# A change to a kernel

A Trainium2 kernel in Tile. Each change is traced through the code before it is run; then its result is given, and at the end why.

## The inputs

The reference program's inputs, by name, type and shape:

~~~text
L0_attn_a_x: float32 [8, 512, 128]
L0_attn_a_W_in: float32 [128, 128]
L0_attn_a_Kx: float32 [64, 1, 3]
L0_attn_a_Kz: float32 [64, 1, 3]
L0_attn_a_W_xproj: float32 [24, 64]
L0_attn_a_W_dt: float32 [64, 8]
L0_attn_a_b_dt: float32 [64]
L0_attn_a_A_log: float32 [64, 8]
L0_attn_a_D: float32 [64]
L0_attn_a_W_out: float32 [128, 128]
L0_attn_b_Wq: float32 [128, 128]
L0_attn_b_bq: float32 [128]
L0_attn_b_Wk: float32 [128, 128]
L0_attn_b_bk: float32 [128]
L0_attn_b_Wv: float32 [128, 128]
L0_attn_b_bv: float32 [128]
L0_attn_b_Wo: float32 [128, 128]
L0_attn_b_bo: float32 [128]
L0_ffn_w_router: float32 [128, 8]
L0_ffn_w_gating: float32 [128, 8]
L0_ffn_w_gate: float32 [8, 128, 512]
L0_ffn_w_up: float32 [8, 128, 512]
L0_ffn_w_down: float32 [8, 512, 128]
~~~

## The kernel

This version passes the check below. Parts that the changes do not touch are left out, as marked.

~~~python
from contextlib import ExitStack
import concourse.bass as bass
import concourse.tile as tile
from concourse import mybir
from concourse._compat import with_exitstack
from concourse.masks import make_identity
F32 = mybir.dt.float32
F32R = mybir.dt.float32r
BF16 = mybir.dt.bfloat16
I32 = mybir.dt.int32
AF = mybir.ActivationFunctionType
ALU = mybir.AluOpType
AX = mybir.AxisListType
PSUM = bass.MemoryType.PSUM
DRAM = bass.MemoryType.DRAM
P = 128
B, L, DIM = 8, 512, 128
NT = L // P
HALF = L // 2
INNER, DSTATE, DTRANK = 64, 8, 8
NSTEP = DSTATE // 2
NE, FF = 8, 512
NFC = FF // P
HEADS, HD = 16, 8
NPAIR = HEADS // 2
CHUNK, LEFT = 10, 25
NEG_INF = -1e30
EPS = 1e-5
V_BIAS = 2.0
NQS = 3
# ... lines 31 to 40 stand in the diff
LEAD = 1.0
LN_E_1 = 0.541324854612918
QTILES = [(0, 110), (110, 100), (210, 100), (310, 100), (410, 102)]
# ... lines 44 to 50 stand in the diff
A_PBC = A_CONV + 3
A_ALOG = A_PBC + 32
A_BDT = A_ALOG + NSTEP
A_D = A_BDT + 1
A_WOUT = A_D + 1
A_COLS = A_WOUT + 2 * P
# ... lines 57 to 70 left out
TABLES = {AF.Silu: (18,), AF.Exp: (0, 6), AF.Ln: (6,), AF.Tanh: (0, 18)}
INF = float("inf")
LAGS = {"T": 0.2, "A": 0.15, "V": 0.15, "P": 0.08}
# ... lines 74 to 76 left out
EDGE = 0.1
FIRST = 0.6
LATE = 0.3
SIDE = 0.6
# ... lines 81 to 87 stand in the diff
    n = 1
    for d in ap.shape[1:]:
        n *= d
    return n
class Clock:
    def __init__(self):
        self.end = dict.fromkeys("TAVPS", 0.6)
# ... lines 95 to 177 left out
    def run(self, key, name, out, args, kw, after, wait):
        c = self.cost(key, name, out, args, kw)
        start = max(self.end[key] + wait, after, self.now if key == "T" else self.based(key))
# ... lines 181 to 187 left out
        self.end[key] = start + c
        if key == "S":
            start = max(start, self.now)
            row = out.shape[-1]
            rows = out.shape[0] * size(out) // row
# ... lines 193 to 198 left out
class Engine:
    def __init__(self, real, key, clock):
        self.real, self.key, self.clock = real, key, clock
        self.last = None
    def __getattr__(self, name):
        f = getattr(self.real, name)
        def call(*args, after=0.0, **kw):
# ... lines 206 to 211 left out
            return self.clock.run(self.key, name, out, args, kw, after, wait)
        return call
class Lanes:
    def __init__(self, clock):
        self.clock = clock
        self.lanes = []
        self.urgent = []
# ... lines 219 to 221 left out
    def are_free(self, what, n=1):
        free = self.free[what]
        return len(free) >= n and max(free[:n]) <= self.clock.now
    def take(self, what, n=1):
        while not self.are_free(what, n):
            yield lambda: self.are_free(what, n)
# ... lines 228 to 235 stand in the diff
    def start(self, lane):
        c = self.clock
        need, ready = lane[1:3]
        if callable(need):
            return 0.0 if need() else INF
        if need == "T":
            return c.now if c.based("T", ready) + (0.0 if lane in self.urgent else SIDE) <= c.now else INF
        return min((max(c.end[key], c.based(key, ready)) for key in need), default=0.0)
    def tick(self):
        c = self.clock
        any_ = False
        while True:
            c.now = max(c.now, c.end["T"])
            first, best = c.now + AHEAD, None
# ... lines 250 to 256 stand in the diff
                return any_
            any_ = True
            lanes, lane = best
            was = c.hop, c.base
            c.base, c.hop = lane[2], {}
            try:
                r = next(lane[0])
                need, other = r if isinstance(r, tuple) else (r, 0.0)
                lane[1], lane[2] = need, ({**c.base[0], **c.hop}, other if c.hop else max(c.base[1], other))
            except StopIteration:
                lanes.remove(lane)
            finally:
                c.hop, c.base = was
    def idle(self):
        if not self.tick():
            self.clock.now += 0.03
@with_exitstack
def block_kernel(ctx: ExitStack, tc: tile.TileContext, x, pack_a, pack_b, pack_c, w_qkv, mask, mask_t, w_o,
                 w_gate, w_up, w_down, out):
    nc = tc.nc
    clock = Clock()
    lanes = Lanes(clock)
    pe = Engine(nc.tensor, "T", clock)
# ... lines 280 to 282 left out
    sp = Engine(nc.sync, "S", clock)
    const = ctx.enter_context(tc.tile_pool(name="const", bufs=1))
    dram = ctx.enter_context(tc.tile_pool(name="dram", bufs=1, space=DRAM))
    lnp = ctx.enter_context(tc.tile_pool(name="lnp", bufs=LNB))
    fp = ctx.enter_context(tc.tile_pool(name="fp", bufs=2))
    qp = ctx.enter_context(tc.tile_pool(name="qp", bufs=1))
    ps = ctx.enter_context(tc.tile_pool(name="ps", bufs=8, space=PSUM))
    mctx = ExitStack()
    msb = mctx.enter_context(tc.tile_pool(name="m_sb", bufs=2))
    lanes.pool("bank", 8)
    held = {"experts": 0, "others": 0}
# ... lines 294 to 298 left out
    def quicker(n, bias):
        v = max(clock.end["V"], clock.based("V")) + n / 960
        p = max(clock.end["P"], clock.based("P")) + n / 450
        return dve if v + bias < p else pool
    def either(n):
        a = max(clock.end["A"], clock.based("A")) + n / 1200
        v = max(clock.end["V"], clock.based("V")) + n / 960
        return dve.tensor_copy if v < a else act.copy
# ... lines 307 to 316 left out
    def side(shape, name):
        return (yield from sides((shape, name)))[0]
    def freed(t, who="others"):
        held[who] -= 1
        lanes.give("bank", t + TO_PE)
        return t
# ... lines 323 to 346 left out
    pa = msb.tile([P, A_COLS], F32, name="pa", bufs=1)
# ... lines 348 to 351 left out
    sp.dma_start(out=pb, in_=pack_b)
    maskt = const.tile([QMAX, LEFT + QMAX], F32, name="maskt")
    sp.dma_start(out=maskt, in_=mask)
    ident = const.tile([P, P], F32, name="ident")
# ... lines 356 to 363 left out
    def matmul3(dst, w, v, start=True, stop=True, after=0.0):
        pe.matmul(dst, w[0], v[0], start=start, stop=False, after=after)
        pe.matmul(dst, w[0], v[1], start=False, stop=False)
        return pe.matmul(dst, w[1], v[0], start=False, stop=stop)
    half_power = const.tile([P, NT], F32, name="half_power")
    nc.gpsimd.memset(half_power, -0.5)
    def layernorm(xc, tag, nt=NT):
        yield from lanes.take("ln")
        st = lnp.tile([P, NT, 6], F32, tag="ln_st", name=f"st_{tag}")
# ... lines 373 to 404 left out
    def normalised(xc, tag, halves, nt=NT, give=True):
# ... lines 406 to 409 left out
        tp = yield from side([P, L], f"tp_{tag}")
# ... lines 411 to 415 left out
        tp = tp[:, : nt * P]
        act.copy(hi, tp)
        yield "V"
        freed(dve.tensor_tensor(lo, tp, hi.bitcast(F32), ALU.subtract))
        yield "T"
        return hi, lo
    def table(name, number):
        if clock.table != number:
            nc.scalar.preload_act_table_set(name)
            clock.table = number
            clock.end["A"] = max(clock.end["A"], clock.now) + 1.28
    def mamba_consts(sb, mc):
        table("natural_log_exp_and_others", 6)
        route_consts()
        yield "A", pa_there
        mc["win"] = yield from split_const(pa[:, A_WIN : A_WIN + P], P, "win", sb)
        yield "T", pc_there
        wp = yield from side([P, P], "wdt_ps")
        pe.matmul(wp, pc[:, 0:P], pc[:, P : 2 * P], start=True, stop=True)
        wdt = sb.tile([P, P], F32, name="wdt", bufs=1)
# ... lines 436 to 441 stand in the diff
        yield "A"
        act.activation(sp_, alog, AF.Abs)
        act.activation(sp_, sp_, AF.Exp, scale=-1.0)
        act.activation(sp_, sp_, AF.Ln, bias=1.0)
        yield "V"
        dve.scalar_tensor_tensor(sp_, alog, 0.0, sp_, ALU.max, ALU.add)
        dve.tensor_scalar(nega, sp_, 1e-4, -1.0, ALU.add, ALU.mult)
        yield "A"
        cap = sb.tile([P, NSTEP], F32, name="cap", bufs=1)
# ... lines 451 to 453 left out
        mc["nega"], mc["cap"] = nega, cap
        wxz = sb.tile([P, P], F32, name="wxz", bufs=1)
        act.activation(wxz[:INNER], pa[:INNER, A_WOUT : A_WOUT + P], AF.Copy, scale=pa[:INNER, A_D : A_D + 1])
        mc["wxz"] = wxz, act.copy(wxz[INNER:], pa[INNER:, A_WOUT + P : A_WOUT + 2 * P])
    handed = {}
    first = lambda gen: lanes.hurry(gen, FIRST)
    second = lambda gen: lanes.hurry(gen, SECOND)
    def mamba_front(b, sb, consts, xc):
        kc = [pa[:, A_CONV + j : A_CONV + j + 1] for j in range(3)]
        bdt = pa[:, A_BDT : A_BDT + 1]
        def halves():
            return [sb.tile([P, L], F32R, tag=f"xt{i}", name=f"mxt{b}_{i}", bufs=1) for i in range(2)]
        xt = yield from normalised(xc, f"m{b}", halves)
        yield lambda: "win" in consts
        h = yield from side([P, L], f"mh{b}")
        matmul3(h, consts["win"], xt)
        if b == 0:
            first_halves(sb, consts, h)
            return
        yield "A"
# ... lines 474 to 476 left out
        dve.scalar_tensor_tensor(v[:, 1:], h[:, : L - 1], kc[0], v[:, 1:], ALU.mult, ALU.add)
        yield "V"
        freed(dve.scalar_tensor_tensor(v[:, : L - 1], h[:, 1:], kc[2], v[:, : L - 1], ALU.mult, ALU.add))
        yield lambda: b < 2 or (b - 2, 1) in done
        xb = sb.tile([P, L], F32, tag="xb", name=f"mxb{b}")
        zb = sb.tile([P, L], F32, tag="zb", name=f"mzb{b}")
        act.activation(xb[0:INNER, :], v[0:INNER, :], AF.Silu)
# ... lines 484 to 508 stand in the diff
            freed(dve.tensor_scalar(
                delta[:, h * L // 2 : (h + 1) * L // 2], pde[h], bdt, LN_E_1, ALU.add, ALU.min
            ))
        yield "A"
# ... lines 513 to 531 stand in the diff
            a, z = max(cs.start, 1), min(cs.stop, L - 1)
            yield "A"
            table("silu_and_others", 18)
            act.activation(v[:, cs], h[:, cs], AF.Copy, scale=kc[1])
            yield "V"
            dve.scalar_tensor_tensor(
                v[:, a : cs.stop], h[:, a - 1 : cs.stop - 1], kc[0], v[:, a : cs.stop], ALU.mult, ALU.add
            )
            yield "V"
            e = dve.scalar_tensor_tensor(
                v[:, cs.start : z], h[:, cs.start + 1 : z + 1], kc[2], v[:, cs.start : z], ALU.mult, ALU.add
            )
            if c:
                freed(e)
# ... lines 546 to 596 stand in the diff
                yield "A", delta_there
                nega, cap = consts["nega"], consts["cap"]
                table("natural_log_exp_and_others", 6)
                act.activation(delta[:, cs], delta[:, cs], AF.Exp)
                act.activation(delta[:, cs], delta[:, cs], AF.Ln, bias=1.0)
                for p in range(2):
                    yield "A"
                    dec = sb.tile([P, 2, HALF], F32, tag="dec", name=f"mdec0_{c}_{p}", bufs=5)
                    for i in range(2):
                        decs["t", p, i] = act.activation(
                            dec[:, i], delta[:, cs], AF.Exp, scale=nega[:, 2 * p + i : 2 * p + i + 1]
                        )
                    decs[p] = dec
                if c:
                    table("exp_and_others", 0)
                for p in range(2):
                    dec = decs[p]
                    for i in range(2):
                        yield "V", decs["t", p, i]
                        n = 2 * p + i
# ... lines 617 to 634 stand in the diff
            ops = yield from sides(*(([P, DIM], f"mo0_{2 * c + t}") for t in range(2)))
            tiles = [slice(cs.start + t * P, cs.start + t * P + P) for t in range(2)]
            for t, ts_ in enumerate(tiles):
# ... lines 638 to 649 stand in the diff
                        pe.matmul(
                            ops[t], cx[:, i, t * P : (t + 1) * P], pa[:, A_WOUT : A_WOUT + P],
                            start=False, stop=(p == i == 1),
                        )
            yield "V", xo[1]
            part = xo[0][:, 2 * c : 2 * c + 2]
            for t in range(2):
                e = freed(dve.tensor_tensor(part[:, t], part[:, t], ops[t], ALU.add))
            if c:
                yield "S"
                done[0, 1] = sp.dma_start(out=xs[0, 1].rearrange("(t p) d -> p t d", p=P), in_=xo[0])
            add[c](ffn_prep(0, 0, (part, e), 2 * c, 2))
# ... lines 662 to 691 stand in the diff
            nega, cap = consts["nega"], consts["cap"]
            table("natural_log_exp_and_others", 6)
            for i in range(NSTEP):
                decs[i] = delta if i == NSTEP - 1 else sb.tile([P, L], F32, tag="dec", name=f"mdec{b}_{i}", bufs=5)
# ... lines 696 to 727 stand in the diff
        ops = yield from side([P, NT, DIM], f"mo{b}")
        for t in range(NT):
            ts_ = slice(t * P, (t + 1) * P)
            pe.matmul(ops[:, t, :], zb[:, ts_], consts["wxz"][0], start=True, stop=False)
            pe.matmul(ops[:, t, :], acc[:, ts_], pa[:, A_WOUT : A_WOUT + P], start=False, stop=True)
        yield "V", there
        freed(dve.tensor_tensor(xo, xo, ops, ALU.add))
        yield "S"
        store_x(b, 1, xo)
    wgt = {}
    for nm in "gud":
        for e in range(NE):
            wgt[nm, e] = [const.tile([P, FF], F32R, name=f"w{nm}{e}_{i}") for i in range(2)]
    def ffn_weights(sb):
        todo = [(e, nm, src) for e in range(NE) for nm, src in (("g", w_gate), ("u", w_up), ("d", w_down))]
        stages = {}
        def load(i):
            e, nm, src = todo[i]
            t = qp.tile([P, FF], F32, tag=("t0", "t1", "rest")[i % 3], name=f"stage{nm}{e}")
            if nm == "d":
                end = sp.dma_start(
# ... lines 749 to 751 left out
            else:
                end = sp.dma_start(out=t, in_=src[e])
# ... lines 754 to 762 left out
        for i, (e, nm, _) in enumerate(todo):
# ... lines 764 to 780 left out
    ready = {}
    def ffn_prep(k, b, xc, t0=0, nt=NT):
        nm = f"f{k}_{b}_{t0}"
        cols = slice(t0 * P, (t0 + nt) * P)
        def halves():
            if t0 == 0:
                ready[k, b] = [fp.tile([P, L], F32R, tag=f"xt{i}", name=f"xt{i}_{nm}") for i in range(2)], 0
# ... lines 788 to 792 left out
        ready[k, b] = ready[k, b][0], cols.stop
# ... lines 794 to 828 left out
        pool.tensor_tensor(cw, prv[:, :, 0], prv[:, :, 1], ALU.mult)
        yield "V"
        dve.tensor_reduce(s4, cw, AX.X, ALU.add)
        pool.tensor_tensor(z, s8v[:, :, 0], s8v[:, :, 1], ALU.mult)
        pool.tensor_scalar(z, z, 1e-9, 1.0, ALU.mult, ALU.mult)
# ... lines 834 to 838 left out
        pool.tensor_tensor(cw, cw, s4[:, :, None].to_broadcast([P, nt, NE]), ALU.mult)
        yield "T"
        cps = yield from side([NT * NE, P], f"cps_{nm}")
        n = nt * NE
        pe.transpose(cps[:n], cw.rearrange("p t e -> p (t e)"), ident)
        yield "V"
        cwt = fp.tile([NT * NE, P], F32, tag="cwt", name=f"cwt_{nm}")
        freed(dve.tensor_copy(cwt[:n], cps[:n]))
        yield "S"
# ... lines 848 to 856 stand in the diff
    def ffn_finish(k, b, acc):
        xo, there = yield from load_x(b, 2 * k + 1, f"fo{k}_{b}")
        yield "T", there
        tp = yield from side([P, NT, DIM], f"yp{k}_{b}")
        for t in range(NT):
            pe.transpose(tp[:, t, :], acc[:, t * P : (t + 1) * P], ident)
        yield "V"
        freed(dve.tensor_tensor(xo, xo, tp, ALU.add))
        yield "S"
        store_x(b, 2 * k + 2, xo)
    def ffn_stream():
        pending = []
        spread = []
        state = {}
        ends = {}
        def passes(k, b):
            whole = slice(0, L)
            if k or b:
                return [(e, whole) for e in range(NE)]
            parts = [(e, slice(c * HALF, c * HALF + HALF)) for c in range(2) for e in range(SPLIT)]
            return parts + [(e, whole) for e in range(SPLIT, NE)]
        def weighted(k, b, e, cs, y, there):
# ... lines 879 to 884 left out
            if e == 0:
                left[0] -= 1
                if cs.start == 0:
                    state["acc", k, b] = fp.tile([P, L], F32, tag="acc", name=f"acc{k}_{b}", bufs=2)
                freed(dve.tensor_tensor(state["acc", k, b][:, cs], y, cwb, ALU.mult), "experts")
                spread.pop(0)
                return
            acc = state["acc", k, b][:, cs]
# ... lines 893 to 899 left out
        def spreads():
            for k in range(2):
                for b in range(B):
                    todo = passes(k, b)
                    for i, (e, cs) in enumerate(todo):
                        at = k * B + b + (i * NFC + NFC - 1) / (len(todo) * NFC)
                        yield lambda: ("cw", k, b) in done and done["cw", k, b][2] >= cs.stop
                        yield lambda: pos[0] >= at and len(spread) < 2
                        cwd, there, _ = done["cw", k, b]
# ... lines 909 to 916 left out
        def can(f, hs, sure=0.0):
            return len(hs) > 2 and clock.there(hs[2] + sure) and (f > 0 or bank("experts", MOST + 1))
        def downs():
            while len(pending) > SHALLOW:
                f, hs = pending[0][4:]
# ... lines 922 to 965 left out
        for k in range(2):
            for b in range(B):
                todo = passes(k, b)
                for n, (e, cs) in enumerate(todo):
# ... lines 970 to 976 left out
                    for f in range(NFC):
# ... lines 978 to 985 left out
                        hs = [
# ... lines 987 to 1000 left out
        while pending:
            f, hs = pending[0][4:]
# ... lines 1003 to 1006 left out
    def attention_consts():
        raw = qp.tile([P, 3, P], F32, tag="rest", name="wqkv")
        there = sp.dma_start(out=raw, in_=w_qkv) + 1.5
        yield "A", there
        consts = []
# ... lines 1012 to 1017 left out
    def attention_prep(b, consts):
# ... lines 1019 to 1023 left out
        for m, (bcol, order) in enumerate(((B_BQ, Q_PIECES), (B_BK, K_PIECES))):
# ... lines 1025 to 1028 left out
            qd = dram.tile([2, len(order), P // 2, L], BF16, tag=f"qd{m}", name=f"aqd{b}_{m}", bufs=2)
# ... lines 1030 to 1039 left out
            rest = qp.tile([P, L], F32, tag="rest", name=f"arest{b}_{m}")
# ... lines 1041 to 1056 left out
        vf = qp.tile([P, L], F32, tag="rest", name=f"avf{b}")
        freed(act.activation(vf, vp, AF.Identity, bias=pb[:, B_BV : B_BV + 1]))
# ... lines 1059 to 1063 left out
        vs = qp.tile([P, NT, P], F32, tag="rest", name=f"avs{b}")
        freed(act.copy(vs, vt))
        yield "S"
        vd = dram.tile([L, P], F32, tag="vd", name=f"avd{b}", bufs=2)
        e = sp.dma_start(out=vd.rearrange("(t p) d -> p t d", p=P), in_=vs)
        heads[b] = stacks[0], stacks[1], vd, e + 3.0
    def attention_preps():
        yield lambda: "weights" in done
        consts = yield from attention_consts()
        for b in range(B):
            yield lambda: (b, 2) in done and (b < 2 or ("heads", b - 2) in done)
            yield from attention_prep(b, consts)
    steps = [(b, t) for b in range(B) for t in range(len(QTILES))]
    units = [(b, t, i) for b, t in steps for i in range(2)]
    def attention(sb):
        loaded, v_there, maxima_of, scored, maxed, pts, outs, masked = {}, {}, {}, {}, {}, {}, {}, {}
        maskk = sb.tile([KMAX, QMAX + QSTEP], F32, name="maskk")
        maskk_there = sp.dma_start(out=maskk, in_=mask_t)
        wo = sb.tile([P, P], F32, name="wo")
        wo_there = sp.dma_start(out=wo, in_=w_o)
# ... lines 1084 to 1089 stand in the diff
        def constants():
# ... lines 1091 to 1097 stand in the diff
        def window(t):
            q0, nq = QTILES[t]
            k0 = max(0, q0 - LEFT)
            return q0, nq, k0, q0 + nq - k0
        def load(s):
            b, t = steps[s]
            q0, nq, k0, nk = window(t)
            qd, kd, _, there = heads[b]
            yield "S", there
# ... lines 1107 to 1114 stand in the diff
            _, _, k0, nk = window(t)
            _, _, vd, there = heads[b]
            yield "S", there
            vr = sb.tile([KMAX, 4, 4, HD], F32, tag="vr", name=f"avr{s}", bufs=1)
            e = sp.dma_start(out=vr[:nk].rearrange("p i j d -> p (i j d)"), in_=vd[k0 : k0 + nk, :])
# ... lines 1120 to 1123 left out
            dve.tensor_copy(places(vtiles[s % 2])[:nk, :, :, :HD], vr[:nk])
            v_there[s] = clock.end["V"] + LAGS["V"]
        def scores(u):
            b, t, i = units[u]
            s = u // 2
            q0, nq, k0, nk = window(t)
            qs, ks, there = loaded[s]
            yield "T", there
            both = yield from sides(*(([QMAX, 4, KMAX], f"as{u}_{h}") for h in range(2)))
            for j in range(4):
# ... lines 1134 to 1140 stand in the diff
                maxima_of[s] = sb.tile([QMAX, HEADS], F32, tag="mx", name=f"amx{s}", bufs=2)
            off = LEFT if t == 0 else 0
            for h in range(2):
                yield "V"
                for j in range(4):
                    n = NPAIR * h + 4 * i + j
                    rest = sb.tile([QMAX, KMAX], F32, tag="masked", name=f"amasked{u}_{h}_{j}", bufs=2)
                    e = dve.tensor_tensor_reduce(
                        rest[:nq, :nk], both[h][:nq, j, :nk], maskt[:nq, off : off + nk],
                        -1.0, 3e38, ALU.add, ALU.min, maxima_of[s][:nq, n : n + 1],
                    )
                freed(e)
            scored[u] = e
        def maxima(s):
            t = steps[s][1]
# ... lines 1156 to 1178 stand in the diff
        def weights(u):
            b, t, i = units[u]
            s = u // 2
            q0, nq, k0, nk = window(t)
            qs, ks, _ = loaded[s]
            yield "T", maxed[s]
            yield from lanes.take("pt", 2)
            both = yield from sides(*(([KMAX, 4 * QMAX], f"aw{u}_{h}") for h in range(2)))
            both = [w[:nk, : 4 * nq].rearrange("k (j q) -> k j q", j=4) for w in both]
            for j in range(4):
                for h in range(2):
                    n = NPAIR * h + 4 * i + j
                    pe.matmul(both[h][:, j, :], ks[:, n, :nk], qs[:, n, :nq], start=True, stop=True)
            steps_done["w"] = s if i else s - 1
            for h in range(2):
                yield "V"
                pt = sb.tile([KMAX, 4 * QMAX], F32, tag="pt", name=f"apt{u}_{h}", bufs=NPT)
                pt = pt[:nk, : 4 * nq].rearrange("k (j q) -> k j q", j=4)
                k = QMAX if t else 0
                there = freed(dve.tensor_tensor(
# ... lines 1199 to 1209 left out
        def values(s):
            b, t = steps[s]
            q0, nq, _, nk = window(t)
# ... lines 1213 to 1237 left out
        def joined(b, od):
# ... lines 1239 to 1242 left out
            rows = od.rearrange("(r s d) a q -> a s r d q", s=2, d=HD)
# ... lines 1244 to 1262 left out
            ops = yield from side([P, NT, DIM], f"aout{b}")
            for tt in range(NT):
# ... lines 1265 to 1267 left out
            freed(dve.tensor_tensor(xo, xo, ops, ALU.add))
            yield "P"
            pool.tensor_tensor(xo, xo, pb[:, None, B_BO : B_BO + P].to_broadcast([P, NT, DIM]), ALU.add)
            yield "S"
# ... lines 1272 to 1277 left out
                yield from load(s)
        def all_value_loads():
            for s in range(len(steps)):
                yield lambda: steps[s][0] in heads and s in loaded
# ... lines 1282 to 1288 stand in the diff
            for s in range(len(steps)):
                yield lambda: 2 * s + 1 in scored
                yield from maxima(s)
        def all_weights():
            for u in range(n):
                yield lambda: u // 2 in maxed
# ... lines 1295 to 1297 left out
                yield lambda: len(masked.get(s, ())) == 4
                yield from exponentials(s)
        def all_values():
            for s in range(len(steps)):
# ... lines 1302 to 1309 stand in the diff
        lanes.add(all_weights())
        lanes.add(all_maxima())
        lanes.add(all_loads())
        lanes.add(all_value_loads())
        lanes.add(all_scores())
    ctx.enter_context(tc.manual_schedule())
# ... lines 1316 to 1323 stand in the diff
                    yield lambda: ("front", b - 1) in done
                yield from mamba_front(b, sb, mc, xc)
# ... lines 1326 to 1333 stand in the diff
        clock.hold = INF
# ... lines 1335 to 1345 stand in the diff
            lanes.idle() if next(stream) else lanes.tick()
    with ExitStack() as actx:
        attention(actx.enter_context(tc.tile_pool(name="a_sb", bufs=1)))
        for waits in stream:
            lanes.idle() if waits else lanes.tick()
        while lanes.lanes or lanes.urgent:
            lanes.idle()
def layout(i):
# ... lines 1354 to 1357 left out
    pa = np.zeros((P, A_COLS), f)
    pa[:, A_WIN : A_WIN + P] = i["attn_a_W_in"].T
    pa[:INNER, A_CONV : A_CONV + 3] = i["attn_a_Kx"][:, 0, :]
    pa[INNER:, A_CONV : A_CONV + 3] = i["attn_a_Kz"][:, 0, :]
    w = i["attn_a_W_xproj"]
    pa[:INNER, A_PBC : A_PBC + 2 * DSTATE] = w[DTRANK:].T
# ... lines 1364 to 1378 left out
    rows = np.arange(P).reshape(2, NPAIR, HD).transpose(0, 2, 1).reshape(P)
# ... lines 1380 to 1393 left out
def build(arrays):
    import concourse.bacc as bacc
    nc = bacc.Bacc("TRN2", target_bir_lowering=False, num_devices=1)
    args = [
        nc.dram_tensor(name, a.shape, mybir.dt.from_np(a.dtype), kind="ExternalInput").ap()
        for name, a in arrays.items()
    ]
    args.append(nc.dram_tensor("out", (B, L, DIM), F32, kind="ExternalOutput").ap())
# ... lines 1402 to 1411 left out
~~~

## The check

Each version is built for the chip and then run in the instruction-level simulator with its race detector on. The run must end, and the outputs must be finite and agree with the reference within bounds. A version can fail by a data race, a semaphore race, a deadlock, NaN or inf, wrong values, a read of memory that it has not written, or a refusal by the build. The simulator fills memory that was never written with NaN and refuses most reads of bytes that still belong to an earlier tile. Tile gives a tile its slot at its first write; tiles of one tag take their slots in the order in which the code first writes them, while other ready work may be reordered; a deadlock over slots is found when the kernel is built.

## Change 1, to the kernel above

~~~diff
--- before.py
+++ after.py
@@ -31,10 +31,7 @@
 HI_BIAS = 0.7
 P_BIAS = 0.6
 W_BIAS = 0.6
-M_BIAS = 1.0
-M0_BIAS = 0.0
 N_BIAS = 0.6
-PACE = 2.8
 QRANK = 0
 FRANK = 2
 JRANK = 0
@@ -44,7 +41,9 @@
 QMAX = 110
 QSTEP = 102
 KMAX = 127
-KROWS = 8 * HD + 3
+QROWS = 8 * HD + 1
+KROWS = QROWS + 3
+MROWS = 5 * HEADS
 VPLACE = P + 2 * HD
 A_WIN = 0
 A_CONV = A_WIN + P
@@ -81,7 +80,10 @@
 MOST = 6
 OTHERS = 4
 SECOND = 0.1
-SOON = 2
+PRESS = 0.3
+MAMBA_DUE = 1.0
+PREP_DUE = 0.5
+ATT_LEAD = 2.0
 EARLY = 5
 SPLIT = 4
 def size(ap):
@@ -228,8 +230,8 @@
         del self.free[what][:n]
     def give(self, what, t):
         self.free[what].append(t)
-    def add(self, gen, rank=1, ready=0.0):
-        self.lanes.append([gen, "", ({}, ready), rank])
+    def add(self, gen, rank=1, ready=0.0, due=None):
+        self.lanes.append([gen, "", ({}, ready), rank, due])
         self.lanes.sort(key=lambda lane: lane[3])
     def hurry(self, gen, edge=EDGE):
         self.urgent.append([gen, "", ({}, 0.0), edge])
@@ -250,7 +252,10 @@
             for lanes in (self.urgent, self.lanes):
                 for lane in lanes:
                     s = self.start(lane)
-                    edge = lane[3] if lanes is self.urgent else 0.0
+                    if lanes is self.urgent:
+                        edge = lane[3]
+                    else:
+                        edge = PRESS if lane[4] and lane[4]() else 0.0
                     if s <= c.now + max(AHEAD, edge) and s - edge < first:
                         first, best = s - edge, (lanes, lane)
             if best is None:
@@ -436,6 +441,22 @@
         yield "V"
         freed(dve.tensor_copy(wdt, wp))
         mc["wdt"] = wdt
+        wbc = sb.tile([P, P], F32, name="wbc", bufs=1)
+        pick = sb.tile([P, L], F32, tag="dec", name="pick", bufs=5)[:, : 2 * DSTATE]
+        yield "V"
+        dve.tensor_copy(
+            wbc.rearrange("p (c n) -> p c n", c=4), pa[:, None, A_PBC : A_PBC + 32].to_broadcast([P, 4, 32])
+        )
+        mc["wbc"] = wbc
+        dve.tensor_tensor(pick, ident[:, : 2 * DSTATE], ident[:, 32 : 32 + 2 * DSTATE], ALU.add)
+        yield "P"
+        sel = sb.tile([P, 2 * NSTEP, 2, INNER], F32R, name="sel", bufs=1)
+        for m in range(2):
+            rows = pick[:, m * DSTATE : m * DSTATE + DSTATE].rearrange("p (s i) -> p i s", s=2)
+            pool.tensor_copy(
+                sel[:, m * NSTEP : m * NSTEP + NSTEP], rows[:, :, :, None].to_broadcast([P, NSTEP, 2, INNER])
+            )
+        mc["sel"] = sel.rearrange("p n s c -> p n (s c)")
         nega = sb.tile([P, NSTEP], F32, name="nega", bufs=1)
         alog = pa[:, A_ALOG : A_ALOG + NSTEP]
         sp_ = sb.tile([P, NSTEP], F32, tag="sp_a", name="sp_a", bufs=1)
@@ -484,25 +505,12 @@
         there = clock.end["A"] + LAGS["A"]
         act.activation(xb[INNER:P, :], v[0:INNER, :], AF.Silu)
         there2 = clock.end["A"] + LAGS["A"]
-        yield "T", there
-        pbc = yield from side([P, P], f"mbc{b}")
-        for t in range(NT):
-            pe.matmul(
-                pbc[32 * t : 32 * t + 32], pa[0:INNER, A_PBC : A_PBC + 32], xb[0:INNER, t * P : (t + 1) * P],
-                start=True, stop=True,
-            )
         yield "T", there2
         pde = yield from sides(*(([P, L // 2], f"mde{b}_{h}") for h in range(2)))
         for h in range(2):
             hs = slice(INNER * h, INNER * h + INNER)
             pe.matmul(pde[h], consts["wdt"][hs], xb[hs, h * L // 2 : (h + 1) * L // 2], start=True, stop=True)
-        yield "A"
-        bct = sb.tile([P, P], F32, tag="bct", name=f"mbct{b}", bufs=1)
-        freed(act.activation(bct, pbc, AF.Tanh))
-        act.activation(zb, v, AF.Silu)
-        yield "S"
-        bcd = dram.tile([32, L], F32, tag="bcd", name=f"mbcd{b}", bufs=2)
-        bcd_there = sp.dma_start(out=bcd.rearrange("c (t q) -> t c q", t=NT), in_=bct)
+        bc, bc_there = yield from rows_bc(b, sb, consts, xb, L, second_act=lambda: act.activation(zb, v, AF.Silu))
         yield "V"
         delta = sb.tile([P, L], F32, tag="dec", name=f"mdelta{b}", bufs=5)
         for h in range(2):
@@ -513,19 +521,31 @@
         table("natural_log_exp_and_others", 6)
         act.activation(delta, delta, AF.Exp)
         act.activation(delta, delta, AF.Ln, bias=1.0)
-        handed[b] = xb, zb, delta, bcd, bcd_there, clock.end["A"] + LAGS["A"]
+        handed[b] = xb, zb, delta, bc, bc_there, clock.end["A"] + LAGS["A"]
+    def rows_bc(b, sb, consts, xb, n, second_act=None, c=0):
+        pbc = (yield from side([P, L], f"mbc{b}_{c}"))[:, :n]
+        pe.matmul(pbc, consts["wbc"], xb, start=True, stop=True)
+        yield "A"
+        bc = sb.tile([P, L], F32R, tag="bc", name=f"mbc{b}_{c}")[:, :n]
+        act.activation(bc, pbc, AF.Tanh)
+        act.activation(pbc[32:64], pbc[32:64], AF.Tanh)
+        if second_act:
+            second_act()
+        yield "V"
+        there = freed(dve.tensor_tensor(bc[32:64], pbc[32:64], bc[32:64].bitcast(F32), ALU.subtract))
+        return bc, there
+    def spread(dst, consts, bc, i, m):
+        return pe.matmul(dst, consts["sel"][:, m * NSTEP + i], bc, start=True, stop=True)
     def first_halves(sb, consts, h):
         kc = [pa[:, A_CONV + j : A_CONV + j + 1] for j in range(3)]
         bdt = pa[:, A_BDT : A_BDT + 1]
         v = sb.tile([P, L], F32, tag="v", name="mv0", bufs=1)
         xb = sb.tile([P, L], F32, tag="xb", name="mxb0")
         zb = sb.tile([P, L], F32, tag="zb", name="mzb0")
-        bct = sb.tile([P, P], F32, tag="bct", name="mbct0", bufs=1)
         delta = sb.tile([P, L], F32, tag="dec", name="mdelta0", bufs=5)
-        bcd = dram.tile([32, L], F32, tag="bcd", name="mbcd0", bufs=2)
         xo = now(load_x(0, 0, "mo0"))
         states = {}
-        issued = {"tanh": 0, "x": 0}
+        issued = {"tanh": 0}
         add = first, second
         def half(c):
             cs = slice(c * HALF, c * HALF + HALF)
@@ -546,51 +566,31 @@
             yield "A"
             there = act.activation(xb[0:INNER, cs], v[0:INNER, cs], AF.Silu)
             there2 = act.activation(xb[INNER:P, cs], v[0:INNER, cs], AF.Silu)
-            yield "T", there
-            pbc = yield from side([P, P], f"mbc0_{c}")
-            for t in range(2 * c, 2 * c + 2):
-                pe.matmul(
-                    pbc[32 * t : 32 * t + 32], pa[0:INNER, A_PBC : A_PBC + 32], xb[0:INNER, t * P : (t + 1) * P],
-                    start=True, stop=True,
-                )
             yield "T", there2
             pde = yield from side([P, HALF], f"mde0_{c}")
             hs = slice(INNER * c, INNER * c + INNER)
             pe.matmul(pde, consts["wdt"][hs], xb[hs, cs], start=True, stop=True)
-            yield "A"
-            rows = slice(64 * c, 64 * c + 64)
-            freed(act.activation(bct[rows], pbc[rows], AF.Tanh))
-            z_there = act.activation(zb[:, cs], v[:, cs], AF.Silu)
+            z_there = []
+            bc, bc_there = yield from rows_bc(
+                0, sb, consts, xb[:, cs], HALF, lambda: z_there.append(act.activation(zb[:, cs], v[:, cs], AF.Silu)), c
+            )
             issued["tanh"] += 1
-            yield "S"
-            bcd_there = sp.dma_start(out=bcd.rearrange("c (t q) -> t c q", t=NT)[2 * c : 2 * c + 2], in_=bct[rows])
             yield "V"
             there = freed(dve.tensor_scalar(delta[:, cs], pde, bdt, LN_E_1, ALU.add, ALU.min))
-            add[c](scanned(c, bcd_there, there, z_there))
-        def scanned(c, bcd_there, delta_there, z_there):
+            add[c](scanned(c, bc, bc_there, there, z_there[0]))
+        def scanned(c, bc, bc_there, delta_there, z_there):
             cs = slice(c * HALF, c * HALF + HALF)
-            bbs, ccs, decs, scans = {}, {}, {}, {}
-            def spread(p, m, tag, bufs):
-                t = sb.tile([P, 2, HALF], F32, tag=tag, name=f"m{tag}0_{c}_{p}", bufs=bufs)
-                rows = bcd[m * DSTATE : m * DSTATE + DSTATE, cs].rearrange("(s i) t -> s i t", s=2)
-                for s in range(2):
-                    e = sp.dma_start(
-                        out=t[s * INNER : (s + 1) * INNER],
-                        in_=rows[s, None, 2 * p : 2 * p + 2].to_broadcast([INNER, 2, HALF]),
-                    )
-                return t, e + 0.5
+            bbs, decs, scans = {}, {}, {}
             def inputs():
-                yield "S", bcd_there
                 for p in range(2):
-                    yield lambda: p == 0 or c == 0 or issued["x"] >= 2
-                    t, there = spread(p, 0, "bb", 3)
-                    ccs[p] = spread(p, 1, "cc", 2)
-                    bbs[p] = t, there
-                for p in range(2):
-                    t, there = bbs[p]
-                    yield "PV", there
-                    bbs["x", p] = quicker(L, M0_BIAS).tensor_tensor(
-                        t, t, xb[:, None, cs].to_broadcast([P, 2, HALF]), ALU.mult
+                    yield "T", bc_there
+                    bx = yield from side([P, 2, HALF], f"mbx0_{c}_{p}")
+                    for i in range(2):
+                        e = spread(bx[:, i], consts, bc, 2 * p + i, 0)
+                    yield "V", e
+                    bbs[p] = bx
+                    bbs["x", p] = dve.tensor_tensor(
+                        bx, bx, xb[:, None, cs].to_broadcast([P, 2, HALF]), ALU.mult
                     )
             def steps():
                 yield lambda: issued["tanh"] == 2
@@ -617,18 +617,22 @@
                         dve.tensor_scalar(dec[:, i], dec[:, i], cap[:, n : n + 1], 1e-4, ALU.min, ALU.max)
                     yield lambda: ("x", p) in bbs
                     yield "V", bbs["x", p]
-                    bx = bbs[p][0]
+                    bx = bbs[p]
                     dve.scalar_tensor_tensor(bx, dec, 1.0, bx, ALU.subtract, ALU.mult)
                     yield lambda: c == 0 or ("st", p) in states
                     yield "V"
-                    st = sb.tile([P, 2, HALF], F32, tag="st", name=f"mst0_{c}_{p}", bufs=3)
+                    st = sb.tile([P, 2, HALF], F32, tag="st", name=f"mst0_{c}_{p}")
                     for i in range(2):
                         e = dve.tensor_tensor_scan(
-                            st[:, i], dec[:, i], bx[:, i], states["st", p][:, i, HALF - 1 :] if c else 0.0,
+                            st[:, i], dec[:, i], bx[:, i], states["st", p][:, i : i + 1] if c else 0.0,
                             ALU.mult, ALU.subtract,
                         )
-                    states["st", p] = st
+                    freed(e)
                     scans[p] = st, e
+                    if c == 0:
+                        yield "A"
+                        states["st", p] = sb.tile([P, 2], F32, name=f"mlast{p}", bufs=1)
+                        act.copy(states["st", p], st[:, :, HALF - 1])
             add[c](inputs())
             add[c](steps())
             yield "T", max(z_there, consts["wxz"][1])
@@ -638,12 +642,13 @@
                 pe.matmul(ops[t], zb[:, ts_], consts["wxz"][0], start=True, stop=False)
             for p in range(2):
                 yield lambda: p in scans
-                cc, there = ccs[p]
-                yield "PV", max(scans[p][1], there)
-                cx = bbs[p][0]
-                e = quicker(L, M0_BIAS).tensor_tensor(cx, cc, scans[p][0], ALU.mult)
-                if c == 0:
-                    issued["x"] += 1
+                yield "T", bc_there
+                cc = yield from side([P, 2, HALF], f"mcc0_{c}_{p}")
+                for i in range(2):
+                    e = spread(cc[:, i], consts, bc, 2 * p + i, 1)
+                yield "V", max(scans[p][1], e)
+                cx = sb.tile([P, 2, HALF], F32, tag="acc", name=f"mcx0_{c}_{p}")
+                e = freed(dve.tensor_tensor(cx, cc, scans[p][0], ALU.mult))
                 yield "T", e
                 for t in range(2):
                     for i in range(2):
@@ -662,30 +667,17 @@
         for c in range(2):
             add[c](half(c))
     def mamba_back(b, sb, consts, add):
-        xb, zb, delta, bcd, bcd_there, delta_there = handed.pop(b)
-        bbs, ccs, decs, sts = {}, {}, {}, {}
+        xb, zb, delta, bc, bc_there, delta_there = handed.pop(b)
+        bxs, decs, sts = {}, {}, {}
         summed = [0]
-        def spread(i, m, tag, bufs):
-            t = sb.tile([P, L], F32, tag=tag, name=f"m{tag}{b}_{i}", bufs=bufs)
-            for s in range(2):
-                row = bcd[m * DSTATE + s * NSTEP + i]
-                e = sp.dma_start(
-                    out=t[s * INNER : (s + 1) * INNER], in_=row[None, :].to_broadcast([INNER, L])
-                )
-            return t, e + 0.5
         def inputs():
-            yield "S", bcd_there
-            for i in range(3):
-                bbs[i] = spread(i, 0, "bb", 3)
-                if i < 2:
-                    ccs[i] = spread(i, 1, "cc", 2)
             for i in range(NSTEP):
-                if i == 3:
-                    yield lambda: 0 in sts
-                    bbs[i] = spread(i, 0, "bb", 3)
-                t, there = bbs.pop(i)
-                yield "PV", there
-                bbs["x", i] = t, quicker(L, M_BIAS).tensor_tensor(t, t, xb, ALU.mult)
+                yield lambda: summed[0] >= i - 1
+                yield "T", bc_there
+                bx = yield from side([P, L], f"mbx{b}_{i}")
+                e = spread(bx, consts, bc, i, 0)
+                yield "V", e
+                bxs[i] = bx, dve.tensor_tensor(bx, bx, xb, ALU.mult)
         def scans():
             yield lambda: "cap" in consts
             yield "A", delta_there
@@ -696,32 +688,32 @@
                 decs["t", i] = act.activation(decs[i], delta, AF.Exp, scale=nega[:, i : i + 1])
             add(clips(cap))
             for i in range(NSTEP):
-                yield lambda: ("x", i) in bbs and ("c", i) in decs
-                bx, there = bbs["x", i]
+                yield lambda: i in bxs and ("c", i) in decs
+                bx, there = bxs[i]
                 yield "V", max(there, decs["c", i])
                 dve.scalar_tensor_tensor(bx, decs[i], 1.0, bx, ALU.subtract, ALU.mult)
-                yield lambda: summed[0] >= i - 1
                 yield "V"
-                st = sb.tile([P, L], F32, tag="st", name=f"mst{b}_{i}", bufs=3)
-                sts[i] = st, dve.tensor_tensor_scan(st, decs[i], bx, 0.0, ALU.mult, ALU.subtract)
+                st = sb.tile([P, L], F32, tag="st", name=f"mst{b}_{i}")
+                sts[i] = st, freed(dve.tensor_tensor_scan(st, decs[i], bx, 0.0, ALU.mult, ALU.subtract))
         def clips(cap):
             for i in range(NSTEP):
                 yield "V", decs["t", i]
                 decs["c", i] = dve.tensor_scalar(decs[i], decs[i], cap[:, i : i + 1], 1e-4, ALU.min, ALU.max)
         add(inputs())
         add(scans())
-        acc, at = None, 0.0
+        acc = sb.tile([P, L], F32, tag="acc", name=f"macc{b}")
         for i in range(NSTEP):
             yield lambda: i in sts
             st, there = sts[i]
-            yield "PV", max(there, ccs[i][1])
-            there = quicker(L, M_BIAS).tensor_tensor(st, ccs[i][0], st, ALU.mult)
-            if i + 2 < NSTEP:
-                ccs[i + 2] = spread(i + 2, 1, "cc", 2)
+            yield "T", bc_there
+            cc = yield from side([P, L], f"mcc{b}_{i}")
+            e = spread(cc, consts, bc, i, 1)
+            yield "V", max(there, e)
+            at = dve.tensor_tensor(cc if i else acc, cc, st, ALU.mult)
             if i:
-                yield "PV", max(there, at)
-                there = quicker(L, M_BIAS).tensor_tensor(st, acc, st, ALU.add)
-            acc, at = st, there
+                yield "V"
+                at = dve.tensor_tensor(acc, cc, acc, ALU.add)
+            freed(at)
             summed[0] = i + 1
         xo, there = yield from load_x(b, 0, f"mo{b}")
         yield "T", at
@@ -848,9 +840,11 @@
         e = sp.dma_start(out=cwd[t0 : t0 + nt].rearrange("t e p -> (t e) p"), in_=cwt[:n])
         done["cw", k, b] = cwd, e, cols.stop
     pos = [0.0]
+    turn = {"front": 1, "back": 1, "prep": 1}
     def ffn_preps():
         for s in range(1, 2 * B):
             k, b = divmod(s, B)
+            turn["prep"] = s
             yield lambda: (b, 2 * k + 1) in done and pos[0] >= s - LEAD
             xc = yield from load_x(b, 2 * k + 1, f"f{k}_{b}")
             yield from ffn_prep(k, b, xc)
@@ -1084,6 +1078,7 @@
         eye = sb.tile([QMAX, QMAX], BF16, name="eye")
         qss = [sb.tile([KROWS, HEADS, QMAX], BF16, name=f"qs{i}") for i in range(NQS)]
         kss = [sb.tile([KROWS, HEADS, KMAX], BF16, name=f"ks{i}") for i in range(NQS)]
+        mps = [sb.tile([QMAX, MROWS // HEADS, HEADS], BF16, name=f"mp{i}") for i in range(2)]
         vtiles = [sb.tile([KMAX, 4 * VPLACE], F32, name=f"v{i}") for i in range(2)]
         def places(v):
             return v.rearrange("p (i c) -> p i c", i=4)[:, :, :P].rearrange("p i (j c) -> p i j c", j=4)
@@ -1091,7 +1086,11 @@
             yield "P"
             pool.tensor_copy(eye, ident[:QMAX, :QMAX])
             for t in kss:
-                pool.memset(t[KROWS - 3 :], 1.0)
+                pool.memset(t[QROWS - 1 :], 1.0)
+            for t in qss:
+                pool.memset(t[QROWS - 1 : QROWS], 0.0)
+            for t in mps:
+                pool.memset(t[:, 3:], 0.0)
             for v in vtiles:
                 pool.memset(v, 0.0)
                 pool.memset(places(v)[:, :, :, HD : 2 * HD], 1.0)
@@ -1107,8 +1106,8 @@
             qs, ks = qss[s % NQS], kss[s % NQS]
             for h in range(2):
                 hs = slice(NPAIR * h, NPAIR * h + NPAIR)
-                sp.dma_start(out=qs[: KROWS - 3, hs, :nq], in_=qd[h, :, :, q0 : q0 + nq])
-                e = sp.dma_start(out=ks[: KROWS - 3, hs, :nk], in_=kd[h, :, :, k0 : k0 + nk])
+                sp.dma_start(out=qs[: QROWS - 1, hs, :nq], in_=qd[h, :, :, q0 : q0 + nq])
+                e = sp.dma_start(out=ks[: QROWS - 1, hs, :nk], in_=kd[h, :, :, k0 : k0 + nk])
             loaded[s] = qs, ks, e
         def load_values(s):
             b, t = steps[s]
@@ -1134,7 +1133,7 @@
                 for h in range(2):
                     n = NPAIR * h + 4 * i + j
                     pe.matmul(
-                        both[h][:nq, j, :nk], qs[: KROWS - 3, n, :nq], ks[: KROWS - 3, n, :nk],
+                        both[h][:nq, j, :nk], qs[:QROWS, n, :nq], ks[:QROWS, n, :nk],
                         start=True, stop=True,
                     )
             if i == 0:
@@ -1156,23 +1155,23 @@
             nq = window(t)[1]
             mx = maxima_of.pop(s)
             yield "P", scored[2 * s + 1]
-            mp = sb.tile([QMAX, 3, HEADS], BF16, tag="mp", name=f"amp{s}", bufs=2)
-            rest = sb.tile([QMAX, HEADS], F32, tag="mr", name=f"amr{s}", bufs=2)
+            mp = mps[s % 2]
+            rest = sb.tile([QMAX, HEADS], F32, tag="mr", name=f"amr{s}", bufs=1)
             pool.tensor_copy(mp[:nq, 0, :], mx[:nq])
             pool.tensor_tensor(rest[:nq], mx[:nq], mp[:nq, 0, :], ALU.subtract)
             pool.tensor_copy(mp[:nq, 1, :], rest[:nq])
             pool.tensor_tensor(mp[:nq, 2, :], rest[:nq], mp[:nq, 1, :], ALU.subtract)
             yield "T"
-            tp = yield from side([3 * HEADS, QMAX], f"amt{s}")
+            tp = yield from side([MROWS, QMAX], f"amt{s}")
             pe.matmul(
                 tp[:, :nq], mp[:nq].rearrange("q c h -> q (c h)"), eye[:nq, :nq], start=True, stop=True
             )
             yield "AV"
             mt = sb.tile([3 * HEADS, QMAX], BF16, tag="mt", name=f"amts{s}", bufs=2)
-            freed(either(nq)(mt[:, :nq], tp[:, :nq]))
+            freed(either(nq)(mt[:, :nq], tp[: 3 * HEADS, :nq]))
             yield "S"
             for c in range(3):
-                row = KROWS - 3 + c
+                row = QROWS + c
                 maxed[s] = sp.dma_start(
                     out=loaded[s][0][row : row + 1, :, :nq], in_=mt[HEADS * c : HEADS * c + HEADS, :nq]
                 )
@@ -1282,7 +1281,7 @@
                 yield from load_values(s)
         def all_scores():
             for u in range(n):
-                yield lambda: u // 2 in loaded and u // 2 - 2 in (-2, -1, *maxed) and pos[0] >= start + u * per_unit
+                yield lambda: u // 2 in loaded and u // 2 - 2 in (-2, -1, *maxed) and pos[0] >= B - ATT_LEAD + u * B / n
                 yield from scores(u)
                 steps_done["s"] = u
         def all_maxima():
@@ -1302,8 +1301,6 @@
                 yield lambda: s in v_there and all((2 * s + i, h) in pts for i in range(2) for h in range(2))
                 yield from values(s)
                 steps_done["v"] = s
-        start = pos[0]
-        per_unit = (2 * B - PACE - start) / n
         lanes.add(constants())
         lanes.add(all_values())
         lanes.add(all_exponentials())
@@ -1316,8 +1313,11 @@
     with mctx:
         sb = msb
         mc = {}
+        def late(part):
+            return lambda: pos[0] >= turn[part] - MAMBA_DUE
         def fronts(seqs):
             for b in seqs:
+                turn["front"] = b
                 xc = first_x
                 if b:
                     xc = yield from load_x(b, 0, f"m{b}")
@@ -1326,8 +1326,9 @@
                 done["front", b] = 0.0
         def backs(seqs):
             for b in seqs:
+                turn["back"] = b
                 yield lambda: b in handed and (b - 1, 1) in done
-                yield from mamba_back(b, sb, mc, second if b < SOON else lanes.add)
+                yield from mamba_back(b, sb, mc, lambda gen: lanes.add(gen, due=late("back")))
         first(fronts(range(1)))
         first(mamba_consts(sb, mc))
         lanes.add(ffn_weights(sb))
@@ -1335,11 +1336,9 @@
         while (0, 0) not in ready or ready[0, 0][1] == 0:
             lanes.idle()
         done["first"] = 0.0
-        lanes.hurry(backs(range(1, SOON)), SECOND)
-        lanes.hurry(fronts(range(1, SOON)), SECOND)
-        lanes.add(backs(range(SOON, B)))
-        lanes.add(fronts(range(SOON, B)))
-        lanes.add(ffn_preps(), rank=0)
+        lanes.add(backs(range(1, B)), due=late("back"))
+        lanes.add(fronts(range(1, B)), due=late("front"))
+        lanes.add(ffn_preps(), rank=0, due=lambda: pos[0] >= turn["prep"] - PREP_DUE)
         lanes.add(attention_preps(), rank=QRANK)
         stream = ffn_stream()
         while "weights" not in done or (B - 1, 1) not in done:
~~~

### Trace

1. Hunks in order.
 - Constants: bias and pace names go. `QROWS` = 65, `KROWS` = 68, `MROWS` = 80.
 - `PRESS`, the `*_DUE` values, `ATT_LEAD` and a fifth lane field `due` change emission order.
 - `mamba_consts`: new `wbc`, `pick` (tag `dec`), `sel` (F32R).
 - `mamba_front`, `half`: the DRAM tile `bcd` and its DMAs give way to `rows_bc` (tag `bc`) and `spread`, a matmul into PSUM.
 - `scanned`, `mamba_back`: `bb`/`cc` become PSUM banks, `st` goes to the default 2 buffers, new tag `acc`, new `mlast` tiles, `issued["x"]` removed.
 - Attention: extra row 64 in `qs`/`ks`, fixed `mps` tiles, `mr` with one buffer, a new score gate.
 - The drivers for fronts, backs and preps use `due`.

2. Names. Do `M_BIAS`, `M0_BIAS`, `PACE` and `SOON` survive anywhere printed? Every printed use is replaced. `lane[4]` is read only for `self.lanes`, whose entries now have five fields; urgent entries have four and take `lane[3]`. `late` precedes the lanes that call it. `ffn_stream` has its own local `spread`, which does not disturb the outer function.

3. `wbc`. `pa[:INNER, A_PBC : A_PBC + 2 * DSTATE]` fills 16 columns, and `np.zeros` supplies the rest unless the left-out layout lines write it. The contraction now covers 128 rows, with `xb[64:]` a second copy of the first 64 rows. The zero rows of `pa` keep it from being counted twice. The four copies place projection row c at partitions 32g + c.

4. `sel`. `pick[k, n]` is 1 for k = n and k = 32 + n. `rows` gives `sel[k, m*4+i, s, c] = pick[k, 8m+4s+i]`. For m=1, i=3, s=1 this is row 15; the removed code read `m * DSTATE + s * NSTEP + i` = 15. The first (m=0, i=0, s=0) gives 0 and a middle one (m=0, i=2, s=1) gives 6. Both m iterations fill all eight blocks.

5. `rows_bc`. ScalarE writes all 128 rows of `bc`, so rows 64–127, which meet zero weights, are finite. ScalarE then does tanh in place in `pbc[32:64]`, fp32, which the Trainium skill allows for PSUM writes. VectorE writes `pbc[32:64]` minus rounded `bc[32:64]`, with one PSUM input and one SBUF input. Rows 0–15 hold the high part and 32–47 the low part, and `sel` adds them. `second_act` appends `z_there[0]` before it is read.

6. PSUM. `bx[:, 0]` and `bx[:, 1]` are 256 fp32 columns each, together one 2 KiB bank, and both use `start=True`. Does the second start destroy the first half? The Trainium skill's PSUM page says a first matmul clears bits and not data, and neither half is accumulated afterwards. The multiply, `scalar_tensor_tensor` and scan each take one PSUM input, `bx`, beside SBUF operands.

7. State between halves. The c=1 scan seeds from `states["st", p][:, i : i + 1]`. `act.copy(states["st", p], st[:, :, HALF - 1])` writes both columns, and the key is set in the same uninterrupted step as the copy. The lambda on `("st", p) in states` therefore puts the write first.

8. Slots of `st` in sequence 0. With two slots, the c=1, p=0 scan needs `st(0,0)` released, whose last reader is the c=0 `cx` multiply. Both are VectorE work. The printed wait is only `("st", p) in states`; the removed `issued["x"] >= 2` guard held back c=1, p=1 only. If the scan were emitted first, the build would find a slot deadlock. Emission favours the multiply: c=0 runs with edge 0.6 against 0.1, it needs two 256-column matmuls after its scan, while c=1 has its own exponentials, clips, input product and subtraction first. This stays a possibility rather than a certainty.

9. Slots later. In `mamba_back`, `inputs` waits `summed[0] >= i - 1`; for i=2 the multiply of step 0 is already emitted, so its `st` slot comes back. For i=3, step 1 is done. The next sequence needs `(b - 1, 1) in done`. For `acc` in sequence 0, each half emits its matmuls on `cx` before making another, so two halves need two slots.
 - `bc`: sequence 1 starts after half 0 reached `ready`; sequence 2 waits for `(0, 1) in done`.
 - `dec`: `pick` is read by GpSimd before `nega` exists, and the decay tiles use `nega`, so `pick`'s slot returns before the sixth tile.

10. Banks. The limit's lines are left out. By printed holds, sequence 0 can have four `ops`, and up to four `bx`, eight in all. Scans need no bank and release `bx`, letting `cc` proceed. A stricter quota of others could make `cc(0,0)` wait behind c=1 inputs and aggravate step 8; the printed lines do not decide it. In a later front, two `pde` plus one `pbc` make three, as before.

11. Space in the mamba pool per partition. Removed: `bb` 6144, `cc` 4096, `bct` 512, one `st` 2048, total 12800 bytes. Added: `wbc` 512, `sel` 4096, `bc` 4096, `acc` 4096, total 12800, plus two `mlast` tiles of 8 bytes padded to 32. The growth is 64 bytes. Attention: `mps` adds 128 and `mr` gives back 64. The full totals are left out.

12. Attention rows. Scores contract 65 rows: row 64 is 0 in `qs` and 1 in `ks`, contributing nothing. Maxima go to rows 65, 66, 67, all below 68, against ones in `ks[64:]`. Could scores read row 64 unwritten? `constants` is the first lane and does its memsets after one `"P"` wait, while scores wait for loads to land. Start partition 64 is quadrant aligned.

13. `mps`. `t[:, 3:]` covers blocks 3 and 4, and `maxima` writes 0–2, so all 80 columns read by the matmul are written. The copy takes `tp[: 3 * HEADS]`, 48 rows. Tile orders reuse at s+2.

14. Gates. With n = 80, unit 10b+9 needs position b + 6.9, below the b + 8 where that sequence's second feed-forward stage begins. The final gate is 13.9. No circular wait arises.

15. Weighing. Arithmetic, row selection, operands and tile writes close. The chief remaining risk is the `st` order of step 8 with the unseen bank quota, a build deadlock if met. The riskiest new access is the c=1 scan reading `mlast`, closed by `yield lambda: c == 0 or ("st", p) in states`. The forecast is that the version passes.

Verdict before the run: it passes the check (chance of passing: 71 in 100).

### Result

The version passed the check.

## Why change 1 passed

A near version deadlocked:

~~~text
DeadlockException: Deadlock detected!
Tile mst0_1_0_372 (needed by I-373, InstTensorScalarPtr from kernel.py::208) is waiting for a slot of tag 'st' of pool 'm_sb' (bufs=2); all of that tag's slots are held by mst0_0_0_326, mst0_0_1_344.
Tile stageu4_435 (needed by I-436, InstDMACopy from kernel.py::208) is waiting for a slot of tag 't1' of pool 'qp' (bufs=1); all of that tag's slots are held by stageu3_366.
If the tiles on a line above must be live at the same time, raise bufs= for their tag or give some of them another tag.
  line 1405, in kernel: nc = build(arrays)
  line 1398, in build: with tile.TileContext(nc) as tc:
~~~

From that version to this one:

~~~diff
--- before.py
+++ after.py
@@ -443,5 +443,5 @@
         mc["wdt"] = wdt
         wbc = sb.tile([P, P], F32, name="wbc", bufs=1)
-        pick = sb.tile([P, 2 * DSTATE], F32, name="pick", bufs=1)
+        pick = sb.tile([P, L], F32, tag="dec", name="pick", bufs=5)[:, : 2 * DSTATE]
         yield "V"
         dve.tensor_copy(
@@ -625,10 +625,13 @@
                     for i in range(2):
                         e = dve.tensor_tensor_scan(
-                            st[:, i], dec[:, i], bx[:, i], states["st", p][:, i, HALF - 1 :] if c else 0.0,
+                            st[:, i], dec[:, i], bx[:, i], states["st", p][:, i : i + 1] if c else 0.0,
                             ALU.mult, ALU.subtract,
                         )
                     freed(e)
-                    states["st", p] = st
                     scans[p] = st, e
+                    if c == 0:
+                        yield "A"
+                        states["st", p] = sb.tile([P, 2], F32, name=f"mlast{p}", bufs=1)
+                        act.copy(states["st", p], st[:, :, HALF - 1])
             add[c](inputs())
             add[c](steps())
~~~

The riskiest spot is the second half's scan in `scanned`. Removing `bufs=3` leaves tag `st` with two slots, and the first half's tiles `mst0_0_0` and `mst0_0_1` fill both. The rule, from the message: a tile waits for a slot of its tag until a holder is released. A holder is released only after all its accessors.

In the near version `states["st", p] = st` made the second half's scan read `states["st", p][:, i, HALF - 1 :]` as its seed. So `mst0_1_0`, whose first write is that scan, waited for `mst0_0_0`, which that same scan still had to read. `mst0_0_1` was likewise kept for the scan of p = 1. No order resolves this, and the message's first waiting line names exactly these three tiles. The waiting `stageu4` is likely a follower of the stall; the message does not link it.

In this version `act.copy(states["st", p], st[:, :, HALF - 1])` moves the last column into `mlast{p}`, which has its own storage. The readers of `mst0_0_0` are then the copy and the `cx` multiply, both first-half work that does not need `mst0_1_0`. In the earlier passing kernel the seed also read `st`, but the third slot protected it.

On a chip. No chip run of this version is shown, and a pass in the simulator leaves that open.

The trace in hindsight. The forecast was right. Step 8 found the tight tag and named the `cx` multiply as the release, but left the order a "possibility"; the pass settles that the emitted order builds. Step 7 cited the `mlast` copy only for its write order, not for ending the seed's hold on `st`, which the near version shows is the decisive point.

Two steps are false. Step 8 says that the removed `issued["x"] >= 2` guard "held back c=1, p=1 only". In the old `inputs` both multiplies came after the loop with that guard, and the scan of p = 0 waits for `("x", p) in bbs`, so the guard also held back the c=1, p=0 scan. Step 12: "`constants` is the first lane". `lanes.add` sorts by rank, and `attention_preps` (rank `QRANK` = 0) stands ahead of the rank 1 default of `constants`; it is first only among the lanes that `attention` adds.

The byte sums (12800 against 12800), the row 15 and the gate 13.9 recount correctly. Step 10's quota, step 3's zero columns and the totals of step 11 rested on left-out lines.

To carry over. When a change lowers the `bufs` of a tag, check whether a tile's first write, or work that follows it, must still read the older tiles of that tag that hold all its slots. A carried column copied to its own tile removes that hold, after which the remaining readers must be able to finish without the new tile.
